# A change to a kernel

A Trainium2 kernel in raw Bass. Each change is traced through the code before it is run; then its result is given, and at the end why.

## The inputs

From the reference program:

~~~python
kernel_name = 'mk_prb_d1_jaxref_r8_8197c9'
_drawn_inputs = setup_inputs
def setup_inputs(seed: int=0):
    np.random.seed(seed)
    _w = jnp.asarray
    def _L0_attn_setup():
        import jax, jax.numpy as jnp
        import numpy as np
        D_MODEL = 256
        H = 16
        D_K = D_MODEL // H
        key = jax.random.key(seed)
        ks = jax.random.split(key, 9)
        b, n, d = (2, 256, D_MODEL)
        s = 1.0 / np.sqrt(d)
        return {'x': jax.random.normal(ks[0], (b, n, d), jnp.float32), 'Wq': jax.random.normal(ks[1], (d, d), jnp.float32) * s, 'bq': jax.random.normal(ks[2], (d,), jnp.float32) * 0.01, 'Wk': jax.random.normal(ks[3], (d, d), jnp.float32) * s, 'bk': jax.random.normal(ks[4], (d,), jnp.float32) * 0.01, 'Wv': jax.random.normal(ks[5], (d, d), jnp.float32) * s, 'bv': jax.random.normal(ks[6], (d,), jnp.float32) * 0.01, 'Wo': jax.random.normal(ks[7], (d, d), jnp.float32) * s, 'bo': jax.random.normal(ks[8], (d,), jnp.float32) * 0.01}
    _L0_attn_in = _L0_attn_setup()
    def _L0_ffn_setup():
        import jax, jax.numpy as jnp
        import numpy as np
        H = 256
        E = 16
        K = 4
        I = 176
        IS = 176 * 2
        B, S = (1, 128)
        key = jax.random.key(seed)
        ks = jax.random.split(key, 9)
        scale = 0.02
        return {'hidden_states': jax.random.normal(ks[0], (B, S, H), dtype=jnp.float32), 'gate_w': jax.random.normal(ks[1], (E, H), dtype=jnp.float32) * scale, 'w_gate': jax.random.normal(ks[2], (E, H, I), dtype=jnp.float32) * scale, 'w_up': jax.random.normal(ks[3], (E, H, I), dtype=jnp.float32) * scale, 'w_down': jax.random.normal(ks[4], (E, I, H), dtype=jnp.float32) * scale, 'sw_gate': jax.random.normal(ks[5], (H, IS), dtype=jnp.float32) * scale, 'sw_up': jax.random.normal(ks[6], (H, IS), dtype=jnp.float32) * scale, 'sw_down': jax.random.normal(ks[7], (IS, H), dtype=jnp.float32) * scale}
    _L0_ffn_in = _L0_ffn_setup()
    _d = {'L0_attn_x': _L0_attn_in['x'], 'L0_attn_Wq': _L0_attn_in['Wq'], 'L0_attn_bq': _L0_attn_in['bq'], 'L0_attn_Wk': _L0_attn_in['Wk'], 'L0_attn_bk': _L0_attn_in['bk'], 'L0_attn_Wv': _L0_attn_in['Wv'], 'L0_attn_bv': _L0_attn_in['bv'], 'L0_attn_Wo': _L0_attn_in['Wo'], 'L0_attn_bo': _L0_attn_in['bo'], 'L0_ffn_gate_w': _L0_ffn_in['gate_w'], 'L0_ffn_w_gate': _L0_ffn_in['w_gate'], 'L0_ffn_w_up': _L0_ffn_in['w_up'], 'L0_ffn_w_down': _L0_ffn_in['w_down'], 'L0_ffn_sw_gate': _L0_ffn_in['sw_gate'], 'L0_ffn_sw_up': _L0_ffn_in['sw_up'], 'L0_ffn_sw_down': _L0_ffn_in['sw_down']}
    _x0 = _d['L0_attn_x']
    _d['L0_attn_x'] = jax.random.normal(jax.random.fold_in(jax.random.key(seed), 1), (4, 1024, 256), dtype=_x0.dtype)
    del _x0
    return _d
def setup_inputs(seed=0):
    import zlib
    import numpy as np
    out = dict(_drawn_inputs(seed))
    spreads = {}
    factors = {'L0_attn_bq': 64.0,
     'L0_attn_bk': 64.0,
     'L0_attn_bv': 36.409,
     'L0_attn_bo': 39.848,
     'L0_ffn_gate_w': 8.0,
     'L0_ffn_w_gate': 8.0,
     'L0_ffn_w_up': 8.0,
     'L0_ffn_w_down': 7.998,
     'L0_ffn_sw_gate': 2.907,
     'L0_ffn_sw_up': 2.878,
     'L0_ffn_sw_down': 2.875,
     'L0_attn_Wq': 3.5,
     'L0_attn_Wk': 3.512,
     'L0_attn_Wv': 2.761}
    for name, (base, spread) in spreads.items():
        noise = np.random.default_rng([zlib.crc32(name.encode()), seed]).standard_normal(out[name].shape)
        drawn = base * np.exp(spread * noise) if base else spread * noise
        out[name] = jnp.asarray(drawn.astype(out[name].dtype))
    for name, factor in factors.items():
        out[name] = (out[name] * factor).astype(out[name].dtype)
    return out
~~~

## The kernel

This version passes the check below. Parts that the changes do not touch are left out, as marked.

~~~python
from contextlib import ExitStack
import concourse.bass as bass
from concourse import mybir
F32 = mybir.dt.float32
F16 = mybir.dt.float16
BF16 = mybir.dt.bfloat16
I32 = mybir.dt.int32
U32 = mybir.dt.uint32
ALU = mybir.AluOpType
ACT = mybir.ActivationFunctionType
AX = mybir.AxisListType
P = 128
XS = 64.0
WS = 256.0
HS = 8.0
# ... lines 16 to 20 left out
NB = 3
MASKED = -1e30
LN_EPS = 1e-5
def token_mixer_with_experts(nc, x, wq, bq, wk, bk, wv, bv, wo, bo,
                             gate_w, w_gate, w_up, w_down, sw_gate, sw_up, sw_down, out):
    B, N, D = x.shape
    T = B * N
    E, _, I = w_gate.shape
    SH = sw_gate.shape[1] // I
    EW = E + SH
    H, DK = 16, D // 16
    TOPK = 4
    HC = D // P
    IP = I // 2
    TT = T // P
    CH = 512
    NCH = T // CH
    TPC = CH // P
    HG = H // 4
    NG = B * HG
    KT = N // P
    QC = N // CH
    UT = T * TOPK // P + E
    RS = UT * P
    STK = TERMS * DK
    STM = STK + 2
# ... lines 47 to 58 left out
    with keep:
        def alloc(ctx):
            def sb(name, shape, dt=F32):
                return ctx.enter_context(nc.sbuf_tensor(name, shape, dt))
# ... lines 63 to 67 left out
        sb, _, sem = alloc(keep)
        ident16 = sb("ident16", [P, P], F16)
        idh = sb("idh", [P, 2, P], BF16)
        ident = sb("ident", [P, P])
# ... lines 72 to 74 left out
        maskq = sb("maskq", [P, 2, P], BF16)
        maskk = sb("maskk", [P, 2, P], BF16)
# ... lines 77 to 89 left out
        s.rsum_d, s.alloc, s.ident16, s.idh, s.ident, s.gu_w, s.dn_w, s.woP = rsum_d, alloc, ident16, idh, ident, gu_w, dn_w, woP
        s.maskq, s.maskk, s.logits, s.entry, s.slot_i, s.tile_e, s.B, s.N = maskq, maskk, logits, entry, slot_i, tile_e, B, N
        s.D, s.T, s.E, s.I, s.SH, s.EW, s.H, s.DK = D, T, E, I, SH, EW, H, DK
        s.TOPK, s.HC, s.IP, s.TT, s.CH, s.NCH, s.TPC, s.HG = TOPK, HC, IP, TT, CH, NCH, TPC, HG
        s.NG, s.KT, s.QC, s.UT, s.RS, s.STK, s.STM = NG, KT, QC, UT, RS, STK, STM
# ... lines 95 to 103 left out
def load_keys_and_queries(sp, s, g):
    b, hg, buf = g // s.HG, g % s.HG, g % NB
    for e in range(2):
        for dst, src, blocks in ((s.Ks, s.k_d, ((0, 0), (1, 1), (2, 0))), (s.Qs, s.q_d, ((0, 0), (1, 0), (2, 1)))):
            for n, a in blocks:
                r = 64 * e + n * s.DK
                sp.dma_start(dst[r:r + s.DK, buf].rearrange("r j t -> r (j t)"),
                             src[b, a, hg, e].rearrange("r j t -> r (j t)")).then_inc(s.qk_in[buf], 16)
QK_LOADS = 12
def load_values(sp, s, g):
    b, hg, buf = g // s.HG, g % s.HG, g % NB
    sp.dma_start(s.Vs[:, buf, 0:s.KT * s.VW], s.v_d[b, hg]).then_inc(s.v_in[buf], 16)
def prepare(nc, s):
    D, E, HC, H, DK, TT, TPC, CH, NCH = s.D, s.E, s.HC, s.H, s.DK, s.TT, s.TPC, s.CH, s.NCH
    I, IP, HG, SH = s.I, s.IP, s.HG, s.SH
# ... lines 119 to 121 left out
    with ExitStack() as ctx:
        sb, ps, sem = s.alloc(ctx)
# ... lines 124 to 178 left out
        def _(sp):
# ... lines 180 to 190 left out
            for hg in range(HG):
                for h in range(4):
                    r = (4 * hg + h) * DK
                    sp.dma_start(s.woP[32 * h:32 * h + DK, hg, :], s.wo[r:r + DK, :]).then_inc(wo_in, 16)
# ... lines 195 to 225 left out
        def _(pool):
            def load_x(p, src):
                pool.dma_start(X[:, p], src.rearrange("(j p) d -> p j d", p=P)).then_inc(x_in[p], 16)
            def load_expert(n, g, u, d):
                pool.dma_start(gu[:, n, :, 0, :], g.rearrange("(c p) i -> p c i", p=P)).then_inc(gu_in[n], 16)
                pool.dma_start(gu[:, n, :, 1, :], u.rearrange("(c p) i -> p c i", p=P)).then_inc(gu_in[n], 16)
                pool.dma_start(dn[:, n], d.rearrange("(c p) n -> p c n", p=IP)).then_inc(gu_in[n], 16)
# ... lines 233 to 249 left out
            for b in range(NB):
                pool.memset(s.Vs[:, b, s.KT * s.VW:], 0.0)
# ... lines 252 to 254 left out
            def halves(t, compare, fill, sign):
# ... lines 256 to 263 left out
            halves(s.idh, ALU.not_equal, 1.0, 1)
            halves(s.maskq, ALU.is_ge, MASKED, 1)
            halves(s.maskk, ALU.is_ge, MASKED, -1)
            def step(c, p, first, last):
# ... lines 268 to 270 left out
                for n in range(EPC):
                    e = c * EPC + n
                    pool.wait_ge(lo_made, 2 * (c * EPC + n + 1))
                    load_expert(n, *(w[bass.ds(e, 1)].rearrange("o r c -> (o r) c") for w in (s.w_gate, s.w_up, s.w_down)))
# ... lines 275 to 278 left out
        def expert_parts(c, n):
            e = slice(E + n, E + n + 1) if c is None else bass.ds(c * EPC + n, 1)
# ... lines 281 to 283 left out
        def _(act):
            def root(c):
                act.wait_ge(rv_done, c + 1)
                act.activation(rstd[:, :], rv[:, :], ACT.Sqrt, scale=XS * XS).then_inc(rstd_done, 1)
# ... lines 288 to 293 left out
            def columns(c, p):
                for j in range(TPC):
                    if j % 2 == 0:
                        act.wait_ge(turned, TPC * c + j + 2)
                    if j == 0 and not (isinstance(c, int) and c < 2):
                        act.wait_ge(xt_st, 16 * (c - 1))
                        act.wait_ge(v_done, 2 * (c - 1))
                    act.activation(XT[:, p, j].rearrange("p a c t -> p (a c t)"), tp[j // 2][:, j % 2],
                                   ACT.Copy).then_inc(xt_done, 1)
            def weights_high(c, n):
                (gh, _), (dh, _) = expert_parts(c, n)
                done = 0 if c is None else c + 1
                act.wait_ge(gu_in[n], 48 * (done + 1))
                act.activation(gh, gu[:, n], ACT.Copy, scale=WS).then_inc(hi_made, 1)
                act.activation(dh, dn[:, n], ACT.Copy, scale=WS).then_inc(hi_made, 1)
            def product(c, i):
# ... lines 310 to 313 left out
                act.activation(F[:, i % 2], qk[i % 2][:, :], ACT.Identity, scale=QS / (XS * WS), bias=bias)
                if not (isinstance(c, int) and c == 0):
                    act.wait_ge(qk_st[i], 16 * c)
                act.activation(F2[:, i, 0], qk[i % 2][:, :], ACT.Identity, scale=QS / (XS * WS),
                               bias=bias).then_inc(f1_done, 1)
            def step(c, p, first, last):
# ... lines 320 to 327 left out
                if more(p, last):
                    columns(c + 1, 1 - p)
                act.wait_ge(lg_done, c + 1)
                act.activation(s.logits[:, bass.ds(c * TPC, TPC), :], lg[:, :, :], ACT.Copy,
                               scale=1.0 / (XS * WS)).then_inc(lg_out, 1)
# ... lines 333 to 335 left out
            for i in range(2):
                for h in range(HC):
                    to = F[:, i, h * D:(h + 1) * D].rearrange("p (g e r j) -> p e g r j", g=HG, e=2, j=2)
                    of = w32[:, i, h].rearrange("p (g j e r) -> p e g r j", g=HG, e=2, j=2)
                    for e in range(2):
                        act.activation(to[:, e], of[:, e], ACT.Copy, scale=WS).then_inc(w_scaled, 1)
# ... lines 342 to 344 left out
            act.activation(w16[:, 2, 0], w32[:, 2], ACT.Copy, scale=WS).then_inc(w_hi, 1)
            act.wait_ge(gt_out, 1)
            act.activation(g16[:, 0], gT32[:, :, :], ACT.Copy, scale=WS).then_inc(w_hi, 1)
            act.wait_ge(b_scaled, 1)
            rows_high(0, 0)
            columns(0, 0)
            for n in range(SH):
# ... lines 352 to 354 left out
        def _(dve):
# ... lines 356 to 371 left out
            def normalise(c, p):
# ... lines 373 to 375 left out
                newton(c, 2, dve.tensor_scalar(nw[:, 2], nw[:, 1], -0.5 / (XS * XS), 1.5, ALU.mult, ALU.add))
# ... lines 377 to 389 left out
            def values(c, i):
# ... lines 391 to 393 left out
                for g in range(HG):
                    gc = slice(4 * g * DK, 4 * (g + 1) * DK)
                    dve.scalar_tensor_tensor(
                        out=Vg[:, g, 2 * i:2 * i + 2, :, 0:DK],
                        in0=vp[i][:, :, gc].rearrange("p j (h e) -> p j h e", h=4), scalar=1.0 / (XS * WS),
                        in1=bvb[:, gc].rearrange("p (j h e) -> p j h e", j=1, h=4).broadcast_to([P, 2, 4, DK]),
                        op0=ALU.mult, op1=ALU.add).then_inc(v_out, 1)
            def weights_low(c, n):
                (gh, gl), (dh, dl) = expert_parts(c, n)
                done = n if c is None else SH + c * EPC + n
                dve.wait_ge(hi_made, 2 * done + 1)
                dve.scalar_tensor_tensor(out=gl, in0=gu[:, n], scalar=WS, in1=gh,
                                         op0=ALU.mult, op1=ALU.subtract).then_inc(lo_made, 1)
                dve.wait_ge(hi_made, 2 * done + 2)
                dve.scalar_tensor_tensor(out=dl, in0=dn[:, n], scalar=WS, in1=dh,
                                         op0=ALU.mult, op1=ALU.subtract).then_inc(lo_made, 1)
            def step(c, p, first, last):
# ... lines 411 to 431 left out
            dve.scalar_tensor_tensor(out=w16[:, 2, 1], in0=w32[:, 2], scalar=WS, in1=w16[:, 2, 0],
                                     op0=ALU.mult, op1=ALU.subtract).then_inc(w_lo, 1)
            dve.wait_ge(w_hi, 4)
            dve.scalar_tensor_tensor(out=g16[:, 1], in0=gT32[:, :, :], scalar=WS, in1=g16[:, 0],
# ... lines 436 to 440 left out
            for n in range(SH):
# ... lines 442 to 444 left out
        def _(pe):
# ... lines 446 to 456 left out
            def step(c, p, first, last):
# ... lines 458 to 474 left out
                for j in range(TPC):
                    terms = [(a, b, h) for a in range(2) for b in range(2) for h in range(HC)]
                    for n, (a, b, h) in enumerate(terms):
# ... lines 478 to 493 left out
            for c in range(HC):
                last = pe.transpose(gt[:, c], g32[:, c * P:(c + 1) * P], s.ident[0:E, 0:E])
# ... lines 496 to 499 left out
def route(nc, s):
    TT, E, TOPK, UT, RS = s.TT, s.E, s.TOPK, s.UT, s.RS
    with ExitStack() as ctx:
        sb, ps, sem = s.alloc(ctx)
# ... lines 504 to 535 left out
        UC = (UT + P - 1) // P
# ... lines 537 to 552 left out
        def _(pool):
# ... lines 554 to 561 left out
            pool.iota(zslot[:, :, 0], [[0, UT]], base=s.T, channel_multiplier=1)
# ... lines 563 to 571 left out
        def _(sp):
# ... lines 573 to 576 left out
        def _(act):
# ... lines 578 to 580 left out
        def _(pe):
# ... lines 582 to 590 left out
        def _(dve):
# ... lines 592 to 612 left out
            then(dve.scalar_tensor_tensor(out=s.entry[:, :, :].bitcast(F32)[:, :, 1].rearrange("p (t k) -> p t k", k=TOPK),
                                          in0=top8[:, :, 0:TOPK], scalar=1.0 / (HS * WS),
# ... lines 615 to 649 left out
            then(dve.tensor_scalar(pt_f[:, :], pf, float(UT), None, ALU.mult))
            then(dve.scalar_tensor_tensor(out=slot_f[:, :], in0=hi_f[:, :], scalar=1.0 - P * UT, in1=pt_f[:, :],
# ... lines 652 to 654 left out
            dve.tensor_copy(s.tile_e[:, :], te_p[:, :, :].rearrange("p c t -> p (c t)")[:, 0:UT]).then_inc(routed, 1)
def attention_and_experts(nc, s):
    D, N, B, H, DK, HG, NG, KT, QC, CH, TT = s.D, s.N, s.B, s.H, s.DK, s.HG, s.NG, s.KT, s.QC, s.CH, s.TT
    STK, STM, VW = s.STK, s.STM, s.VW
    E, SH, I, IP, HC, UT, TOPK, T = s.E, s.SH, s.I, s.IP, s.HC, s.UT, s.TOPK, s.T
    Qs, Ks, Vs, qk_in, v_in = s.Qs, s.Ks, s.Vs, s.qk_in, s.v_in
    assert N == 2 * CH and HG == 4 and QC == 2
    with ExitStack() as ctx:
        sb, ps, sem = s.alloc(ctx)
        PB = 3
        probs = sb("probs", [P, PB, 4 * CH])
        part = sb("part", [P, 2, 2, 2, 2, KT])
        rmax = sb("rmax", [P, 2, 4 * KT])
        nm = sb("nm", [4 * KT, 2, 2, P], F16)
# ... lines 669 to 673 left out
        YA = sb("YA", [P, KT, D])
        slots = sb("slots", [P, UT, 2], I32)
        GB, AHEAD = 8, 6
        XG = sb("XG", [P, GB, 2, HC, P], F16)
        XC = sb("XC", [P, 2, 2, HC, P], F16)
# ... lines 679 to 685 stand in the diff
        smp = ps("smp", [P, 2, CH])
        stp = ps("stp", [P, 2, CH])
        pvp = ps("pvp", [P, CH])
# ... lines 689 to 695 stand in the diff
        wop = outs[:, 1]
        last_tiles = [smp[:, 0, 0:D], smp[:, 1, 0:D], stp[:, 0, 0:D], stp[:, 1, 0:D], gup[:, 0:D], turn[:, 0:D], yp,
                      pvp[:, 0:D]]
# ... lines 699 to 711 stand in the diff
                out += [(j, ((0, 0, P, 0), (2, 0, 3 * P, P))),
                        (j, ((1, 0, 2 * P, 0), (5, CH, 2 * P, 2 * P))),
                        (j, ((3, 0, CH, 0),)), (j, ((4, 0, CH, 0),)), (j, ((5, 0, CH, 0),)),
# ... lines 715 to 717 left out
        MAXP = max_pieces()
        MP = len(MAXP)
        STEPS = [(q, t, max(0, t * P - q * CH)) for q in range(QC) for t in range((q + 1) * CH // P)]
        NST = len(STEPS)
# ... lines 722 to 743 stand in the diff
        mT_done = sem("mT_done"); nm_a = sem("nm_a"); nm_done = sem("nm_done"); nm_in = sem("nm_in")
        st_done = sem("st_done"); exp_done = sem("exp_done"); pv_done = sem("pv_done"); oe_done = sem("oe_done")
        sums_in = sem("sums_in"); rec_done = sem("rec_done"); rec_st = sem("rec_st"); rb_in = sem("rb_in")
# ... lines 747 to 750 left out
        xp_done = sem("xp_done"); xc_done = sem("xc_done"); gu_done = sem("gu_done"); th_done = sem("th_done")
        sg_done = sem("sg_done"); hf_done = sem("hf_done"); hT_done = sem("hT_done"); hh_done = sem("hh_done"); hl_done = sem("hl_done")
        y_done = sem("y_done"); yo_done = sem("yo_done"); added = sem("added")
# ... lines 754 to 756 left out
        def _(pool):
# ... lines 758 to 760 left out
            pool.dma_start(s.out[T:T + P, :], YA[:, 0]).then_inc(added, 16)
# ... lines 762 to 772 left out
            def scatter_add(r):
                pool.wait_ge(yo_done, TT + r + 1)
                pool.wait_ge(added, 16 * adds_before(r))
                pool.indirect_dma_start(s.out, bass.IndirectOffsetOnAxis(ap=slots[:, r, 0:1], axis=0),
                                        Y[:, r % YB], None, compute_op=ALU.add).then_inc(added, 16)
            def add_attention(b, h, adds):
                t0 = h * KT // 2
                pool.wait_ge(ya_done, b * KT + t0 + KT // 2)
                pool.wait_ge(added, 16 * adds)
                row = (b * KT + t0) * P
                pool.dma_start(s.out[row:row + CH, :].rearrange("(t p) d -> p t d", p=P),
                               YA[:, t0:t0 + KT // 2], accum_op=ALU.add).then_inc(added, 16)
# ... lines 785 to 787 left out
                pool.wait_ge(out_st[i], 16 * TT // YB)
            for r in range(UT):
# ... lines 790 to 799 stand in the diff
        @block.sync
        def _(sp):
            def send_max(g):
                sp.wait_ge(nm_done, g + 1)
                for e in range(2):
                    for a in range(2):
                        row = 64 * e + STK + a
                        sp.dma_start(Qs[row:row + 1, g % NB].rearrange("o j (t q) -> o (j t) q", q=P),
                                     nm[2 * KT * e:2 * KT * (e + 1), g % 2, a, :]).then_inc(nm_in, 16)
# ... lines 809 to 821 left out
            def shared_columns(t):
                if t >= 2:
                    sp.wait_ge(gu_done, SH * (t - 1))
# ... lines 825 to 827 left out
                    sp.wait_ge(yo_done, t - 1)
                sp.dma_start(xs[:, t % 2], s.xf[t * P:(t + 1) * P, :]).then_inc(xs_in[t % 2], 16)
# ... lines 830 to 841 stand in the diff
            for t in range(2):
                shared_columns(t)
                shared_rows(t)
            send_max(0)
            for g in range(NG):
                for n in range(SLOTS):
                    if n == 0 and g + 2 < NG:
                        if g:
                            sp.wait_ge(st_done, SLOTS * g)
# ... lines 851 to 853 left out
                    if n == 1 and g + 2 < NG:
                        if g:
                            sp.wait_ge(pv_done, NST * g)
# ... lines 857 to 883 stand in the diff
                    for e in range(2):
                        rows = slice(64 * e, 64 * e + STK)
                        last = pe.matmul(banks[:, e, col:col + w], Qs[rows, buf, j, t * P:(t + 1) * P],
                                         Ks[rows, buf, j, k0:k0 + w], start=i == 0, stop=k0 + w <= t * P,
# ... lines 888 to 900 stand in the diff
                q, t, q0 = STEPS[st]
                w = CH - q0
# ... lines 903 to 905 left out
                if SLOTS * g + n:
                    pe.wait_ge(exp_done, SLOTS * g + n)
                diag = t * P >= q * CH
                for i, j in enumerate(pairs):
                    for e in range(2):
                        rows = slice(64 * e, 64 * e + STM)
                        last = pe.matmul(stp[:, e, i * w:(i + 1) * w], Ks[rows, buf, j, t * P:(t + 1) * P],
                                         Qs[rows, buf, j, q * CH + q0:(q + 1) * CH], start=i == 0, stop=not diag,
# ... lines 914 to 921 stand in the diff
                w = CH - q0
                buf = g % NB
                if st == 0:
# ... lines 925 to 927 left out
                pe.wait_ge(exp_done, SLOTS * g + LAST[st] + 1)
                for h in range(4):
                    o = t * VW + h * (DK + 1)
                    last = pe.matmul(pvp[32 * h:32 * h + 32, q0:CH], Vs[:, buf, o:o + 2 * DK],
                                     probs[:, st % PB, h * w:(h + 1) * w], start=t == 0,
                                     stop=t == (q + 1) * CH // P - 1, tile_position=(0, 32 * h))
                last.then_inc(pv_done, 1)
            def project_groups(bank, t, begin, end):
                for hg in range(begin, end):
                    last = pe.matmul(bank, OT[:, hg, t * P:(t + 1) * P], s.woP[:, hg, :],
                                     start=hg == 0, stop=hg == HG - 1)
                return last
            def project(b, t, youts):
                if t == 0:
                    pe.wait_ge(ot_done, QC * HG * (b + 1))
                if b * KT + t:
                    pe.wait_ge(ya_done, b * KT + t)
                pe.wait_ge(yo_done, youts)
                project_groups(wop, t, 0, HG).then_inc(wo_done, 1)
            def weights_of(t, e, *ix):
                if isinstance(e, int):
# ... lines 949 to 971 stand in the diff
                        pe.wait_ge(xc_in[x % 2], 16 * (x // 2 + 1))
                else:
                    x = v - SU
                    pe.wait_ge(xc_done, x + 1)
                e = expert_of(v)
                n = 0
                for a, b in PASSES:
                    for h in range(HC):
                        last = pe.matmul(gup[:, 0:2 * I], XC[:, x % 2, a, h], weights_of(s.gu_w, e, b, h, slice(0, 2 * I)),
                                         start=n == 0, stop=n == 5)
                        n += 1
                last.then_inc(gu_done, 1)
            def turn_h(v):
# ... lines 985 to 995 stand in the diff
                if begin and v:
                    pe.wait_ge(yo_done, v // SH if v < SU else TT + v - SU)
                if projected:
                    pe.wait_ge(ya_done, projected)
                e = expert_of(v)
                n = 0
                for c in range(2):
                    for a, b in PASSES:
                        last = pe.matmul(yp, h16[:, v % 2, a, c], weights_of(s.dn_w, e, b, c, slice(0, D)),
                                         start=begin and n == 0, stop=end and n == 5)
                        n += 1
                last.then_inc(y_done, 1)
                if v >= SU:
# ... lines 1009 to 1050 stand in the diff
            for t in range(KT):
                if over[t]:
                    pe.wait_ge(*over[t])
                project_groups(last_tiles[t], t, 0, HG - 1)
            for t in range(KT):
                if t % (KT // QC) == 0:
                    pe.wait_ge(ot_done, QC * (NG - 1) + t // (KT // QC) + 1)
                project_groups(last_tiles[t], t, HG - 1, HG).then_inc(wo_done, 1)
        @block.vector
        def _(dve):
            def reduce_piece(g, m, banks):
                j, blocks = MAXP[m]
                dve.wait_ge(smax_done, MP * g + m + 1)
                for t, k0, w, col in blocks:
                    last = dve.tensor_reduce(part[:, g % 2, k0 // CH, :, j, t], banks[:, :, col:col + w], AX.X, ALU.max)
                last.then_inc(red_done, 1)
            def close_max(g):
                p = g % 2
                dve.wait_ge(red_done, MP * (g + 1))
                dve.tensor_tensor(rmax[:, p, :], part[:, p, 0].rearrange("p e j t -> p (e j t)"),
                                  part[:, p, 1].rearrange("p e j t -> p (e j t)"), ALU.max).then_inc(rmax_done, 1)
            def send_to_rows(g):
                p = g % 2
                dve.wait_ge(mT_done, g + 1)
                dve.tensor_scalar(nm[:, p, 0], mxp, -1.0 / ONES, None, ALU.mult).then_inc(nm_a, 1)
                dve.wait_ge(nm_a, g + 1)
                dve.scalar_tensor_tensor(out=nm[:, p, 1], in0=mxp, scalar=-1.0 / ONES, in1=nm[:, p, 0], op0=ALU.mult,
                                         op1=ALU.subtract).then_inc(nm_done, 1)
# ... lines 1079 to 1088 left out
            def normalise(g):
                b, hg = g // HG, g % HG
                dve.wait_ge(rb_in, 64 * (g + 1))
                if hg == 0 and b:
                    dve.wait_ge(wo_done, KT * b)
                for q in range(QC):
                    dve.tensor_tensor(OT[:, hg, q * CH:(q + 1) * CH], rb[:, q], oe[:, q], ALU.mult).then_inc(ot_done, 1)
            def silu_times_up(v):
                dve.wait_ge(th_done, v + 1)
# ... lines 1098 to 1106 stand in the diff
                dve.tensor_tensor(h16[:, v % 2, 1].rearrange("i c t -> i (c t)"), hp,
                                  h16[:, v % 2, 0].rearrange("i c t -> i (c t)"), ALU.subtract).then_inc(hl_done, 1)
            def shared_out(t):
                dve.wait_ge(y_done, SH * (t + 1))
                dve.wait_ge(xs_in[t % 2], 16 * (t // 2 + 1))
                if t >= YB:
                    dve.wait_ge(out_st[t % YB], 16 * (t // YB))
                dve.scalar_tensor_tensor(out=Y[:, t % YB], in0=yp, scalar=1.0 / (HS * WS), in1=xs[:, t % 2],
                                         op0=ALU.mult, op1=ALU.add).then_inc(yo_done, 1)
            def attention_out(b, t):
                dve.wait_ge(wo_done, b * KT + t + 1)
# ... lines 1118 to 1152 stand in the diff
                        normalise(g - 1)
                    if n == OUT0:
                        out_chunk(g, 0)
# ... lines 1156 to 1163 stand in the diff
            for t in range(KT):
                dve.wait_ge(wo_done, TT - KT + t + 1)
                dve.tensor_copy(YA[:, t], last_tiles[t]).then_inc(ya_done, 1)
        @block.scalar
        def _(act):
            def exps(g, n):
                st, pairs = SCP[n]
                w = CH - STEPS[st][2]
                act.wait_ge(st_done, SLOTS * g + n + 1)
                if n != LAST[st] or len(pairs) == 2:
                    if NST * g + st >= PB:
                        act.wait_ge(pv_done, NST * g + st - PB + 1)
                if len(pairs) == 2:
                    to = probs[:, st % PB, 0:4 * w].rearrange("p (j e w) -> p e j w", j=2, e=2)
                    of = stp[:, :, 0:2 * w].rearrange("p e (j w) -> p e j w", j=2)
                else:
                    j = pairs[0]
                    to = probs[:, st % PB, 2 * j * w:(2 * j + 2) * w].rearrange("p (e w) -> p e w", e=2)
                    of = stp[:, :, 0:w]
                act.activation(to, of, ACT.Exp, scale=float(DK) ** -0.5 / QS ** 2).then_inc(exp_done, 1)
            def gates(v):
                act.wait_ge(gu_done, v + 1)
                if v:
                    act.wait_ge(sg_done, v)
                act.activation(th[:, :], gup[:, 0:I], ACT.Tanh, scale=0.5 / (XS * WS)).then_inc(th_done, 1)
            def high_part(v):
                act.wait_ge(hT_done, v + 1)
                if v >= 2:
                    act.wait_ge(y_done, v - 1)
                act.activation(h16[:, v % 2, 0].rearrange("i c t -> i (c t)"), hp, ACT.Copy).then_inc(hh_done, 1)
            def columns(r):
# ... lines 1195 to 1200 stand in the diff
                    act.wait_ge(sl_in, 16)
                if r < YB:
                    act.wait_ge(out_st[r], 16 * TT // YB)
                else:
                    act.wait_ge(added, 16 * (adds_before(r - YB) + 1))
                weight = slots[:, :, :].bitcast(F32)[:, r, 1:2]
# ... lines 1207 to 1224 stand in the diff
        "L0_ffn_sw_gate", "L0_ffn_sw_up", "L0_ffn_sw_down"]
def kernel(**inputs):
    import numpy as _np
# ... lines 1228 to 1242 left out
~~~

## The check

Each version is built for the chip and then run in the instruction-level simulator with its race detector on. The run must end, and the outputs must be finite and agree with the reference within bounds. A version can fail by a data race, a semaphore race, a deadlock, NaN or inf, wrong values, a read of memory that it has not written, or a refusal by the build. The simulator fills memory that was never written with NaN and refuses most reads of bytes that still belong to an earlier tile.

## Change 1, to the kernel above

~~~diff
--- before.py
+++ after.py
@@ -679,7 +679,8 @@
         xs = sb("xs", [P, 2, D])
         th = sb("th", [P, I])
         sg = sb("sg", [P, I])
-        hf = sb("hf", [P, 2, I])
+        FB = 3
+        hf = sb("hf", [P, FB, I])
         h16 = sb("h16", [IP, 2, 2, 2, P], F16)
         YB = 4
         Y = sb("Y", [P, YB, D])
@@ -689,7 +690,7 @@
         gup = ps("gup", [P, CH])
         turn = ps("turn", [P, CH])
         outs = ps("outs", [P, 2, D])
-        mxp = gup[0:4 * KT, 3 * P:4 * P]
+        mxp = smp[0:4 * KT, 0, 0:P]
         xp = turn[:, 0:2 * P].bitcast(F16)
         hp = turn[0:IP, 2 * P:4 * P]
         yp = outs[:, 0]
@@ -699,13 +700,8 @@
         SLOTS = 20
         SU = TT * SH
         NV = SU + UT
-        B0U = SU // HG
-        BU = UT // (NG - HG)
-        RT = HG * BU
-        MAX_SLOTS = [1, 2, 3, 4, 4, 5, 6, 7, 8, 9, 9, 10, 11, 12, 13, 14, 15, 16]
-        TURN, FINISH, RECIPS, OUT0 = 17, 6, 3, 6
-        PROJECT_AT = {(0, 9): 0, (0, 11): 1, (0, 13): 2, (0, 15): 3, (0, 17): 4, (0, 19): 5, (1, 1): 6, (1, 3): 7}
-        HALF_AFTER = (8, 13)
+        TURN, FINISH, RECIPS, OUT0 = 18, 6, 3, 6
+        PROJECT_FROM = 8
         def max_pieces():
             out = []
             for j in range(2):
@@ -722,22 +718,49 @@
         SCP = []
         for st, (_, _, q0) in enumerate(STEPS):
             SCP += [(st, (0, 1))] if CH - q0 <= CH // 2 else [(st, (0,)), (st, (1,))]
-        assert len(SCP) == SLOTS and MP == len(MAX_SLOTS) == 18
+        assert len(SCP) == SLOTS and MP == TURN
         LAST = [max(n for n, x in enumerate(SCP) if x[0] == st) for st in range(NST)]
         def values_at(n):
             return [st for st in range(NST) if LAST[st] + 1 == n]
-        AT_16 = [n for n in range(SLOTS) if n not in (4, 9, 14, TURN)]
-        AT_12 = [j * SLOTS // 12 for j in range(12)]
-        assert B0U == len(AT_16) and BU == len(AT_12) and TURN not in AT_12
-        def unit_at(g, n):
-            at = AT_16 if g < HG else AT_12
-            if n not in at:
-                return None
-            return (g * B0U if g < HG else SU + (g - HG) * BU) + at.index(n)
+        def project_at(g, n):
+            k = g % HG * SLOTS + n - PROJECT_FROM
+            return k // 2 if g >= HG and k >= 0 and k % 2 == 0 and k // 2 < KT else None
+        def fixed_work(g, n):
+            st, pairs = SCP[n]
+            w = CH - STEPS[st][2]
+            work = 100 + len(pairs) * (w * 5 // 12 + (100 if w < CH or STEPS[st][1] == 4 * STEPS[st][0] else 0))
+            work += 330 if n < TURN and g + 1 < NG else 0
+            work += sum(200 + w * 7 // 6 for w in (CH - STEPS[x][2] for x in values_at(n)))
+            return work + (1750 if project_at(g, n) is not None else 0)
+        def spread_units():
+            halves = []
+            for v in range(NV + LAG):
+                halves += [(0, v)] * (v < NV) + [(1, v - LAG)] * (v >= LAG)
+            cost = [(880 if v < SU else 1200, 980)[h] for h, v in halves]
+            every = [(g, n) for g in range(NG) for n in range(SLOTS)]
+            per_slot = (sum(cost) + sum(fixed_work(g, n) for g, n in every)) / (len(every) - SPARE)
+            first, second, i, used = {}, {}, 0, 0
+            for k, x in enumerate(every):
+                used += fixed_work(*x)
+                for _ in range(2):
+                    if i < len(halves) and used + cost[i] / 2 <= per_slot * (k + 1) and x not in (first, second)[halves[i][0]]:
+                        (first, second)[halves[i][0]][x] = halves[i][1]
+                        used += cost[i]
+                        i += 1
+            assert i == len(halves)
+            return first, second
+        LAG, SPARE = 2, 4
+        FIRST, SECOND = spread_units()
+        second_slot = {v: g * SLOTS + n for (g, n), v in SECOND.items()}
+        def half_after(b, h):
+            last = (b + 1) * HG * SLOTS + PROJECT_FROM + h * KT + KT - 2
+            return max(v - 1 - SU for v in range(SU + 1, NV) if second_slot[v] <= last)
+        HALF_AFTER = {half_after(b, h): (b, h) for b in range(B - 1) for h in range(2)}
+        assert len(HALF_AFTER) == 2 * (B - 1)
         def adds_before(r):
-            return 1 + r + sum(1 for b in range(1, B) for k in HALF_AFTER if (b - 1) * RT + k < r)
+            return 1 + r + sum(1 for k in HALF_AFTER if k < r)
         def adds_before_half(b, h):
-            return adds_before((b - 1) * RT + HALF_AFTER[h] + 1) - 1
+            return adds_before(half_after(b, h) + 1) - 1
         ALL_ADDS = adds_before(UT)
         a_const = sem("a_const")
         smax_done = sem("smax_done"); red_done = sem("red_done"); rmax_done = sem("rmax_done")
@@ -790,10 +813,9 @@
                 scatter_add(r)
                 if r + AHEAD < UT:
                     gather(r + AHEAD)
-                b, k = r // RT + 1, r % RT
-                if k in HALF_AFTER:
-                    h = HALF_AFTER.index(k)
-                    add_attention(b - 1, h, adds_before_half(b, h))
+                if r in HALF_AFTER:
+                    b, h = HALF_AFTER[r]
+                    add_attention(b, h, adds_before_half(b, h))
             for h in range(2):
                 add_attention(B - 1, h, ALL_ADDS)
             pool.wait_ge(added, 16 * (ALL_ADDS + 2))
@@ -830,12 +852,12 @@
             def store_shared(t):
                 sp.wait_ge(yo_done, t + 1)
                 sp.dma_start(s.out[t * P:(t + 1) * P, :], Y[:, t % YB]).then_inc(out_st[t % YB], 16)
-            def after_unit(v):
+            def after_first(v):
                 if v < SU and v % SH == SH - 1 and v // SH + 2 < TT:
                     shared_columns(v // SH + 2)
-                d = v - 2
-                if 0 <= d < SU and d % SH == SH - 1:
-                    t = d // SH
+            def after_second(v):
+                if 0 < v <= SU and (v - 1) % SH == SH - 1:
+                    t = (v - 1) // SH
                     store_shared(t)
                     if t + 2 < TT:
                         shared_rows(t + 2)
@@ -857,27 +879,32 @@
                         load_values(sp, s, g + 2)
                     if n == RECIPS + 1 and g:
                         spread_reciprocals(g - 1)
-                    if n == TURN + 1 and g + 1 < NG:
+                    if n == TURN and g + 1 < NG:
                         send_max(g + 1)
-                    v = unit_at(g, n)
-                    if v is not None:
-                        after_unit(v)
+                    if (g, n) in FIRST:
+                        after_first(FIRST[g, n])
+                    if (g, n) in SECOND:
+                        after_second(SECOND[g, n])
             send_sums(NG - 1)
             spread_reciprocals(NG - 1)
             for i in range(YB):
                 sp.wait_ge(out_st[i], 16 * TT // YB)
         @block.tensor
         def _(pe):
-            def masks(bank, e, col, mask):
-                for a in range(2):
-                    last = pe.matmul(bank[:, col:col + P], s.idh[64 * e:64 * e + 64, a], mask[64 * e:64 * e + 64, a],
-                                     start=False, stop=a == 1, tile_position=(64 * e, 0), skip_group_check=True)
+            def masks(banks, col, mask, halves):
+                for a, begin, end in halves:
+                    for e in range(2):
+                        rows = slice(64 * e, 64 * e + 64)
+                        last = pe.matmul(banks[:, e, col + begin:col + end], s.idh[rows, a], mask[rows, a, begin:end],
+                                         start=False, stop=True, tile_position=(64 * e, 0), skip_group_check=True)
                 return last
             def max_piece(g, m, banks, reduced):
                 j, blocks = MAXP[m]
                 buf = g % NB
                 if m == 0:
                     pe.wait_ge(qk_in[buf], 16 * QK_LOADS * (g // NB + 1))
+                    if g:
+                        pe.wait_ge(nm_done, g)
                 if reduced > 0:
                     pe.wait_ge(red_done, reduced)
                 for i, (t, k0, w, col) in enumerate(blocks):
@@ -888,13 +915,10 @@
                                          tile_position=(64 * e, 0), skip_group_check=True)
                 for t, k0, w, col in blocks:
                     if k0 + w == (t + 1) * P:
-                        for e in range(2):
-                            last = masks(banks[:, e], e, col + w - P, s.maskq)
+                        last = masks(banks, col + w - P, s.maskq, ((0, 0, P), (1, P // 2, P)))
                 last.then_inc(smax_done, 1)
-            def turn_max(g, units):
+            def turn_max(g):
                 pe.wait_ge(rmax_done, g + 1)
-                if units:
-                    pe.wait_ge(hf_done, units)
                 pe.transpose(mxp, rmax[:, g % 2, :], s.ident[:, :]).then_inc(mT_done, 1)
             def score_piece(g, n):
                 st, pairs = SCP[n]
@@ -914,8 +938,7 @@
                                          tile_position=(64 * e, 0), skip_group_check=True)
                 if diag:
                     for i, j in enumerate(pairs):
-                        for e in range(2):
-                            last = masks(stp[:, e], e, i * w, s.maskk)
+                        last = masks(stp, i * w, s.maskk, ((1, 0, P), (0, 0, P // 2)))
                 last.then_inc(st_done, 1)
             def values(g, st):
                 q, t, q0 = STEPS[st]
@@ -949,23 +972,24 @@
                     return t[(slice(None), e) + ix]
                 return t[(slice(None), bass.ds(e, 1)) + ix].rearrange("p o i -> p (o i)")
             experts = {}
+            turned_rows, turned_h = [0], [0]
             def turn_rows(r):
                 q = r % GB
                 pe.wait_ge(xg_in[q], 16 * (r // GB + 1))
-                pe.wait_ge(hl_done, SU + r - 2)
+                pe.wait_ge(hl_done, turned_h[0])
                 for a in range(2):
                     for h in range(HC):
                         o = (a * HC + h) * P
                         last = pe.transpose(xp[:, o:o + P], XG[:, q, a, h], s.ident16[:, :])
                 last.then_inc(xp_done, 1)
+                turned_rows[0] += 1
+            def load_expert(r):
                 experts[r] = pe.value_load(s.tile_e[0:1, r:r + 1], min_val=0, max_val=E - 1)
             def expert_of(v):
                 return E + v % SH if v < SU else experts[v - SU]
-            def gate_up(v, maxima):
+            def gate_up(v):
                 if v:
                     pe.wait_ge(hf_done, v)
-                if maxima:
-                    pe.wait_ge(nm_done, maxima)
                 if v < SU:
                     x = v // SH
                     if v % SH == 0:
@@ -985,11 +1009,12 @@
                 pe.wait_ge(hf_done, v + 1)
                 if v:
                     pe.wait_ge(hl_done, v)
-                if v + 2 >= SU and v + 2 < NV:
-                    pe.wait_ge(xc_done, v + 2 - SU + 1)
+                if turned_rows[0]:
+                    pe.wait_ge(xc_done, turned_rows[0])
                 for c in range(2):
-                    last = pe.transpose(hp[:, c * P:(c + 1) * P], hf[:, v % 2, c * IP:(c + 1) * IP], s.ident[:, :])
+                    last = pe.transpose(hp[:, c * P:(c + 1) * P], hf[:, v % FB, c * IP:(c + 1) * IP], s.ident[:, :])
                 last.then_inc(hT_done, 1)
+                turned_h[0] += 1
             def down(v, projected):
                 begin, end = (v % SH == 0, v % SH == SH - 1) if v < SU else (True, True)
                 pe.wait_ge(hl_done, v + 1)
@@ -1009,42 +1034,43 @@
                     del experts[v - SU]
             for m in range(MP):
                 max_piece(0, m, (smp, stp)[m % 2], m - 1)
-            turn_max(0, 0)
+            turn_max(0)
             pe.wait_ge(red_done, MP)
             projected = 0
             youts = 0
             for g in range(NG):
-                b, hg = g // HG, g % HG
                 for n in range(SLOTS):
-                    pieces = [m for m in range(MP) if MAX_SLOTS[m] == n and g + 1 < NG]
-                    if pieces:
-                        max_piece(g + 1, pieces[0], smp, MP * (g + 1) + pieces[0])
+                    a, z = FIRST.get((g, n)), SECOND.get((g, n))
+                    def second_half():
+                        turn_h(z)
+                        if z:
+                            down(z - 1, projected)
+                        return z // SH if z <= SU else TT + z - SU
+                    if a is not None and z is not None:
+                        youts = second_half()
+                    if n < TURN and g + 1 < NG:
+                        max_piece(g + 1, n, smp, MP * (g + 1) + n)
                     score_piece(g, n)
-                    v = unit_at(g, n)
-                    if v is not None:
-                        if SU <= v + 1 < NV:
-                            turn_rows(v + 1 - SU)
-                        gate_up(v, min(g + 2, NG) if n > TURN else g + 1)
-                        if v >= 2:
-                            down(v - 2, projected if b else 0)
-                            youts = (v - 1) // SH if v - 2 < SU else TT + v - 1 - SU
-                        if v >= 1:
-                            turn_h(v - 1)
-                    for m in pieces[1:]:
-                        max_piece(g + 1, m, smp, MP * (g + 1) + m)
                     if n == TURN and g + 1 < NG:
-                        turn_max(g + 1, (unit_at(g, TURN - 1) or unit_at(g, TURN - 2)) + 1)
-                    if b and (hg, n) in PROJECT_AT:
-                        project(b - 1, PROJECT_AT[hg, n], youts)
+                        turn_max(g + 1)
+                    t = project_at(g, n)
+                    if t is not None:
+                        project(g // HG - 1, t, youts)
                         projected += 1
+                    if a is not None:
+                        if SU <= a + 1 < NV:
+                            turn_rows(a + 1 - SU)
+                        gate_up(a)
+                    elif z is not None:
+                        youts = second_half()
                     if n == 0 and g:
                         values(g - 1, NST - 1)
                     for st in values_at(n):
                         values(g, st)
+                    if a is not None and SU <= a + 2 < NV:
+                        load_expert(a + 2 - SU)
             values(NG - 1, NST - 1)
-            down(NV - 2, projected)
-            turn_h(NV - 1)
-            down(NV - 1, 0)
+            down(NV - 1, projected)
             pe.wait_ge(ot_done, QC * (NG - 1))
             over = [(red_done, MP * NG), None, (exp_done, SLOTS * NG), None, (hf_done, NV), (hl_done, NV),
                     (yo_done, TT + UT), (oe_done, QC * NG)]
@@ -1098,9 +1124,9 @@
                 dve.scalar_tensor_tensor(out=sg[:, :], in0=th[:, :], scalar=1.0, in1=gup[:, 0:I],
                                          op0=ALU.add, op1=ALU.mult).then_inc(sg_done, 1)
                 dve.wait_ge(sg_done, v + 1)
-                if v >= 2:
-                    dve.wait_ge(hT_done, v - 1)
-                dve.scalar_tensor_tensor(out=hf[:, v % 2], in0=sg[:, :], scalar=0.5 * HS / (XS * WS) ** 2,
+                if v >= FB:
+                    dve.wait_ge(hT_done, v - FB + 1)
+                dve.scalar_tensor_tensor(out=hf[:, v % FB], in0=sg[:, :], scalar=0.5 * HS / (XS * WS) ** 2,
                                          in1=gup[:, I:2 * I], op0=ALU.mult, op1=ALU.mult).then_inc(hf_done, 1)
             def low_part(v):
                 dve.wait_ge(hh_done, v + 1)
@@ -1118,35 +1144,33 @@
                 if t % (KT // 2) == 0:
                     dve.wait_ge(added, 16 * (adds_before_half(b, t // (KT // 2)) + 1 if b else 1))
                 dve.tensor_copy(YA[:, t], wop).then_inc(ya_done, 1)
-            def after_down(v):
-                if v < SU and v % SH == SH - 1:
-                    shared_out(v // SH)
+            def after_second(v):
+                if 0 < v <= SU and (v - 1) % SH == SH - 1:
+                    shared_out((v - 1) // SH)
             dve.wait_ge(a_const, 1)
             for m in range(MP):
                 reduce_piece(0, m, (smp, stp)[m % 2])
             close_max(0)
             send_to_rows(0)
             for g in range(NG):
-                b, hg = g // HG, g % HG
                 for n in range(SLOTS):
-                    pieces = [m for m in range(MP) if MAX_SLOTS[m] == n and g + 1 < NG]
-                    v = unit_at(g, n)
-                    if v is not None and v >= 2:
-                        low_part(v - 2)
-                    if pieces:
-                        reduce_piece(g + 1, pieces[0], smp)
-                    if n == MAX_SLOTS[-1] and g + 1 < NG:
-                        close_max(g + 1)
-                    if v is not None:
-                        silu_times_up(v)
-                        if v >= 2:
-                            after_down(v - 2)
-                    for m in pieces[1:]:
-                        reduce_piece(g + 1, m, smp)
+                    a, z = FIRST.get((g, n)), SECOND.get((g, n))
+                    if a is not None and z is not None:
+                        low_part(z)
+                        after_second(z)
+                    if n < TURN and g + 1 < NG:
+                        reduce_piece(g + 1, n, smp)
+                        if n == TURN - 1:
+                            close_max(g + 1)
                     if n == TURN and g + 1 < NG:
                         send_to_rows(g + 1)
-                    if b and (hg, n) in PROJECT_AT:
-                        attention_out(b - 1, PROJECT_AT[hg, n])
+                    if project_at(g, n) is not None:
+                        attention_out(g // HG - 1, project_at(g, n))
+                    if a is not None:
+                        silu_times_up(a)
+                    elif z is not None:
+                        low_part(z)
+                        after_second(z)
                     if n == RECIPS and g:
                         reciprocals(g - 1)
                     if n == FINISH and g:
@@ -1156,8 +1180,6 @@
                     if n == 0 and g:
                         out_chunk(g - 1, 1)
             out_chunk(NG - 1, 1)
-            low_part(NV - 2)
-            low_part(NV - 1)
             reciprocals(NG - 1)
             normalise(NG - 1)
             dve.wait_ge(added, 16 * (adds_before_half(B - 1, 1) + 1))
@@ -1195,6 +1217,10 @@
                 act.wait_ge(xp_done, r + 1)
                 act.wait_ge(gu_done, SU + r - 1)
                 act.activation(XC[:, r % 2].rearrange("p a c t -> p (a c t)"), xp, ACT.Copy).then_inc(xc_done, 1)
+            def second_half(v):
+                high_part(v)
+                if v - 1 >= SU:
+                    routed_out(v - 1 - SU)
             def routed_out(r):
                 act.wait_ge(y_done, SU + r + 1)
                 if r == 0:
@@ -1207,18 +1233,16 @@
                 act.activation(Y[:, r % YB], yp, ACT.Copy, scale=weight).then_inc(yo_done, 1)
             for g in range(NG):
                 for n in range(SLOTS):
+                    a, z = FIRST.get((g, n)), SECOND.get((g, n))
+                    if a is not None and z is not None:
+                        second_half(z)
                     exps(g, n)
-                    v = unit_at(g, n)
-                    if v is not None:
-                        if SU <= v + 1 < NV:
-                            columns(v + 1 - SU)
-                        gates(v)
-                        if v - 2 >= SU:
-                            routed_out(v - 2 - SU)
-                        if v >= 1:
-                            high_part(v - 1)
-            routed_out(UT - 2)
-            high_part(NV - 1)
+                    if a is not None:
+                        if SU <= a + 1 < NV:
+                            columns(a + 1 - SU)
+                        gates(a)
+                    elif z is not None:
+                        second_half(z)
             routed_out(UT - 1)
 _INS = ["L0_attn_x", "L0_attn_Wq", "L0_attn_bq", "L0_attn_Wk", "L0_attn_bk", "L0_attn_Wv", "L0_attn_bv",
         "L0_attn_Wo", "L0_attn_bo", "L0_ffn_gate_w", "L0_ffn_w_gate", "L0_ffn_w_up", "L0_ffn_w_down",
~~~

### Trace

1. Hunks in order.
 - `hf` grows from 2 to `FB = 3` slots of 176 fp32 (704 bytes per partition more).
 - `mxp` moves from the `gup` bank to `smp[0:4 * KT, 0, 0:P]`.
 - Fixed unit slots give way to `spread_units()`, with maps `FIRST` and `SECOND`. TURN becomes 18, and projections follow `project_at`.
 - `adds_before` and `HALF_AFTER` derive from `second_slot`; Pool follows them.
 - SP: `after_unit` splits into `after_first` and `after_second`; `send_max` stays at slot 18.
 - PE: `masks` drops half blocks. `max_piece` gains a `nm_done` wait, while `turn_max` and `gate_up` lose waits. `turn_rows` waits `hl_done` on a counter, `turn_h` waits `xc_done` on a counter, and `load_expert` is split off. The slot order changes.
 - DVE: `hf[v % FB]` with a new wait, and a new slot order.
 - ACT: `second_half` and a new slot order.

2. Sizes: T = 4096, TT = 32, SU = 64, UT = 144, NV = 208, NG = 16, 320 slots. The growth in `hf` is small.

3. Masks. For `maskq`, row q = 64a + r is masked where k > q. With a = 1, q >= 64, so only columns 64..127 matter: `(1, P // 2, P)`. For `maskk` the partition is the key and q < k is masked. With a = 0 only columns 0..63 matter: `(0, 0, P // 2)`. The first pass covers the full width in both. Row tiles e = 0 and 1 write different banks. Closed by the `halves` tuples.

4. `mxp` in smp bank 0. The transpose follows `pe.wait_ge(rmax_done, g + 1)`, so all 18 pieces are reduced. The next writer of smp is `max_piece(g + 2, 0)`, which waits `nm_done`, incremented by the last DVE read of `mxp`. Its first matmul has start=True, so the bits left by the transpose are cleared. Closed by `pe.wait_ge(nm_done, g)`.

5. `hf`: silu(v) waits `hT_done` v - 2, meaning `turn_h(v - 3)`. The list order is F(v-1), S(v-3), F(v), and S runs before F inside a shared slot, so PE has issued that turn. No cycle, no overwrite.

6. Schedule costs. The halves sum to 64*880 + 144*1200 + 208*980 = 432960. Fixed work for one group: scores 7432, values 7423, maxima 18*330 = 5940, together 20795 (14855 for g = 15). Adding 24 projections at 1750 gives 368780. `per_slot` = 801740/316 = 2537.15.

7. Question: does a projection, which sets start in the `outs` bank, cut a shared pair's accumulation in `yp`? The first is at slot 88. After slot 79 the half budget is 202972 - 83180 = 119792, and costs through S62 come to 119260. F65, S63, F66 and S64 need 4360 more. Slots 80 to 82 supply 1794 + 1794 + 1050, and the next slots supply more, so S64 (with down(63)) lands well before slot 88. Closed. Bank sharing between `wop` and `yp` is held by `ya_done` with `projected` and `yo_done` with `youts`.

8. Question: `xp` is one buffer in the `turn` bank, so what makes `turn_rows(r)` wait for ACT's read of row block r - 1? `turn_rows` waits `xg_in[q]` and `pe.wait_ge(hl_done, turned_h[0])`, neither of which concerns `xc_done`. The `xc_done` waits are in `turn_h` (`turned_rows[0]`) and in `gate_up(v)` (`xc_done, x + 1`). In the slot of F(a), PE runs `turn_rows(a + 1 - SU)` first and then `gate_up(a)`, so the `gate_up` wait for that earlier block comes after the overwrite. When two F halves stand in neighbouring slots, only a `turn_h` between them protects `xp`.

9. When is there none between? If a slot holds [F(a-1), S(a-3)], S runs at its start, before F(a-1). If the next slot holds F(a) alone, nothing intervenes. A pass over slots 75..78, with the surplus (budget minus used) carried:
 - Entering slot 75 the surplus is -289. n = 15 gives 2537 - 743 = 1794, so 1505: S59, then F62 at 525 >= 440; left -355.
 - Slot 76 (fixed 1487) gives 1050, so 695: S60; left -285. F63 is refused.
 - Slot 77 (fixed 690) gives 1847, so 1562: F63, then S61 at 682 >= 490; left -298.
 - Slot 78 (fixed 512 + 648 = 1160) gives 1377, so 1079: F64 (needs 600); left -121, and S62 is refused.
 So (3, 17) has a = 63, z = 61, and (3, 18) has a = 64 with no z.

10. PE in those slots. At (3,17): turn_h(61), down(60), max_piece, score_piece, `turn_rows(0)`, gate_up(63). At (3,18): score_piece, turn_max(4), `turn_rows(1)`, gate_up(64). ACT at (3,17): second_half(61), exps, `columns(0)` reading `xp`, gates(63).
 `turn_rows(1)` writes the whole of `xp`, which `columns(0)` reads.

11. Could another wait order them?
 - score_piece(3,18) waits exp_done 78, which is exps(3,17). On ACT that precedes `columns(0)`.
 - turn_max waits `rmax_done` 5. DVE's close_max in slot 17 precedes silu_times_up(63), so it does not depend on gates(63).
 - `hl_done` 62 is low_part(61), at the start of DVE's slot 17.
 - gate_up(63) waits `hf_done` 63, which is silu(62); 63 < SU, so there is no `xc_done` wait there.
 - `values_at(17)` is empty, and no projection runs in group 3.
 - `xg_in[1]` is the gather of block 1. The gather's own waits are left out, but the gathers run up to AHEAD = 6 blocks early, and nothing printed ties this one to `xc_done` 1.
 No path leads from `columns(0)` to `turn_rows(1)`. The Trainium skill's PSUM page says that engines need a semaphore guard per bank and quadrant, and that TensorE writing against a ScalarE read collides. Here neither data nor bank is guarded.

12. It recurs: routed pairs cost 2180 against roughly 1500 free per slot, so slots of one and two halves alternate all the way through. The reverse hazard, `hp` against `xp`, is held by `turned_rows` in `turn_h`.

13. Remaining places. `after_second` on SP stores t = (v-1)//2 after yo_done t + 1, and DVE makes shared_out(t) in the same slot, after down(2t+1). ACT's routed_out(v-1-SU) follows down(v-1), and the tail has down(207) with routed_out(143). These counts agree.

14. Ranking: the only fault found is the missing order between ACT's `columns(r - 1)` read of `xp` and PE's `turn_rows(r)`, first met at slot (3, 18). It is unordered on every run, so the race detector should report it before values are compared. Mixed values would be only the follow-on effect. The forecast is a data race on the `turn` bank.

Verdict before the run: it fails with a data race (chance of passing: 5 in 100).

### Result

The version failed with a data race.

~~~text
PsumBankConflict: PSUM bank conflict (core 0): PE WRITE(turn) and the earlier Activation READ(turn) both use PSUM bank 6, partitions 0-31, and nothing orders them: the earlier instruction is Activation instruction #397 and engine PE is only synchronized with Activation instructions through #396.
Prior Instruction I-33768 : ACT Activation wait:S[gu_done]>=63 out=[dt.float16@XC_set:[[1024, 128], [1, 512]]] in=[dt.float16@turn_set:[[1024, 128], [1, 512]], 0, 1, 0] func=ActivationFunctionType.Copy  update:S[xc_done]++1
Current Instruction I-8539 :  PE Matmult wait:S[hl_done]>=62 out=[dt.float16@turn_set:[[1024, 128], [1, 128]]] in=[dt.float16@ident16_set:[[128, 128], [1, 128]], dt.float16@XG_set+512:[[4096, 128], [1, 128]]] start_tensor_calc=True stop_tensor_calc=True is_transpose=True tile_size=(128, 128) tile_position=(0, 0) 
~~~

## Trying a fix

Steps 8 to 11 found this: PE's transpose of XG_set+512, `turn_rows(1)`, waits only `hl_done` 62 while ACT's `columns(0)`, instruction #397, reads `turn` in bank 6; PE knows ACT through #396. A repair needs `xc_done` r before `turn_rows(r)`. The new batch index of `adds_before_half` also misses two DVE callers.

~~~diff
--- before.py
+++ after.py
@@ -978,4 +978,6 @@
                 pe.wait_ge(xg_in[q], 16 * (r // GB + 1))
                 pe.wait_ge(hl_done, turned_h[0])
+                if r:
+                    pe.wait_ge(xc_done, r)
                 for a in range(2):
                     for h in range(HC):
@@ -1143,5 +1145,5 @@
                 dve.wait_ge(wo_done, b * KT + t + 1)
                 if t % (KT // 2) == 0:
-                    dve.wait_ge(added, 16 * (adds_before_half(b, t // (KT // 2)) + 1 if b else 1))
+                    dve.wait_ge(added, 16 * (adds_before_half(b - 1, t // (KT // 2)) + 1 if b else 1))
                 dve.tensor_copy(YA[:, t], wop).then_inc(ya_done, 1)
             def after_second(v):
@@ -1183,5 +1185,5 @@
             reciprocals(NG - 1)
             normalise(NG - 1)
-            dve.wait_ge(added, 16 * (adds_before_half(B - 1, 1) + 1))
+            dve.wait_ge(added, 16 * (adds_before_half(B - 2, 1) + 1))
             for t in range(KT):
                 dve.wait_ge(wo_done, TT - KT + t + 1)
~~~

`columns(r - 1)` stands one F half earlier on ACT and needs only work PE has already issued, so the new wait closes the race without a cycle. Left alone, `attention_out(1, 0)` would wait for the add of batch 1, which itself waits for `ya_done` of batch 1: a deadlock from slot (8, 8). The index b - 1 names the add that frees `YA`. The remaining risk is an order in left-out lines after slot 78. A pass is likely. Chance of passing: 86 in 100.

The patched version passed the check.

The run confirms that the `xc_done` wait cures the race, keeping the computed schedule; it gives up only the unsafe overlap. The patched version was not run on a chip. Calling `turn_rows` after `gate_up(a)`, which waits for the preceding `xc_done`, is another place. No run tested the two DVE hunks alone. The last one shortens a wait that, by the counts, could be met: unpatched it asks for 150 adds, and `ALL_ADDS`, the adds that come before the two halves of batch 3, is 151.

## Why change 1 failed

The rule comes from the message, and the Trainium skill's PSUM page agrees: accesses of two engines to one bank and the same partitions need an order. Before the change, each unit slot ran `turn_rows` and then `turn_h(v - 1)`, whose `xc_done` wait protected the next overwrite. A chip is exposed too: that page reports `PSUM_COLLISION` and wrong reads for an overlapping TensorE write and ScalarE read. How often they would overlap was not run.

The trace in hindsight. Steps 8 to 11 decided it: the slot arithmetic gives exactly the pair in the message. Step 12 is false in one detail, on which nothing rests: slots of one and two halves do not alternate all the way through. Slot 88, for example, carries a projection and 3190 of fixed work against about 2537 per slot, so it takes no half.

The trace missed a second fault, the one that the first try names at `attention_out`. Step 13 did not examine that wait. The wait is for an add that itself needs `ya_done` 12, and batch 1's own copies produce that count. It comes later than slot (3, 18), so the failing run stopped before it. The deadlock is read from the code; no run showed it, and the patched version passes `b - 1`.

Step 3 rests on `halves`, which is left out, and step 11 partly on left-out gather waits. The message settles the latter.

To carry over. When fixed interleaving becomes a computed schedule, check for every buffer that is reused whether its reuse wait sits in the overwriting routine or only in a neighbour that may no longer run between two overwrites. When a helper's index changes meaning, recheck each unchanged caller.
